# Bulk (node-row) streams moved one loop trip later in a five-engine hand-synchronised graph kernel, with product numbering and stage timings redone

A Trainium2 kernel in raw Bass, reviewed for correctness before it was run.

## The reference

~~~python
import numpy as np
import jax
import jax.numpy as jnp
def _softmax(x, axis=-1):
    return jax.nn.softmax(x, axis=axis)
def _gelu(x):
    return jax.nn.gelu(x, approximate=True)
def _silu(x):
    return jax.nn.silu(x)
def _sigmoid(x):
    return jax.nn.sigmoid(x)
def _layernorm(x, axis=-1, eps=1e-05):
    m = jnp.mean(x, axis=axis, keepdims=True)
    v = jnp.var(x, axis=axis, keepdims=True)
    return (x - m) / jnp.sqrt(v + eps)
def _scatter_add(tgt, idx, src, axis=0):
    return tgt.at[idx].add(src)
def _segment_sum(src, seg, n):
    return jax.ops.segment_sum(src, seg, n)
kernel_name = 'mk_gnn_resnorm_d4_gnn_r64_c321eb'
def setup_inputs(seed: int=0):
    np.random.seed(seed)
    _w = jnp.asarray
    def _rec_inputs():
        import jax
        import jax.numpy as jnp
        _gk = jax.random.key(seed)
        x = -0.0001006 + 1 * jax.random.normal(jax.random.fold_in(_gk, 1), (100000, 48), jnp.float32)
        src = jax.random.randint(jax.random.fold_in(_gk, 2), (25000,), 0, 100000, jnp.int32)
        dst = jax.random.randint(jax.random.fold_in(_gk, 3), (25000,), 0, 100000, jnp.int32)
        _o = jnp.argsort(dst, stable=True)
        src = src[_o]
        dst = dst[_o]
        edge_attr_40 = jax.random.uniform(jax.random.fold_in(_gk, 13), (25000, 40), jnp.float32, 0.0, 1)
        edge_weight = jax.random.uniform(jax.random.fold_in(_gk, 15), (25000,), jnp.float32, 0.0, 0.999999)
        node_type_119 = jax.random.randint(jax.random.fold_in(_gk, 16), (100000,), 0, 119, jnp.int32)
        node_vec = jax.random.uniform(jax.random.fold_in(_gk, 17), (100000,), jnp.float32, 0.0, 1.49999)
        return (x, src, dst, edge_attr_40, edge_weight, node_type_119, node_vec)
    x, src, dst, edge_attr_40, edge_weight, node_type_119, node_vec = _rec_inputs()
    def _L0_gnn_setup():
        import jax, jax.numpy as jnp
        import numpy as np
        NUM_NODES = 100000
        key = jax.random.key(seed)
        k1, k2, k3 = jax.random.split(key, 3)
        x = jax.random.normal(k1, (NUM_NODES, 48), dtype=jnp.float32)
        edge_index = jax.random.randint(k2, (2, 25000), 0, NUM_NODES, dtype=jnp.int64)
        edge_weight = jax.random.uniform(k3, (25000,), dtype=jnp.float32)
        return {'x': x, 'edge_index': edge_index, 'edge_weight': edge_weight}
    _L0_gnn_all = _L0_gnn_setup()
    _L0_gnn_in = {k: v for k, v in _L0_gnn_all.items() if k in ()}
    del _L0_gnn_all
    def _L1_gnn_setup():
        import jax, jax.numpy as jnp
        import numpy as np
        CUTOFF = 6.0
        LN_EPS = 1e-05
        key = jax.random.key(seed)
        ks = jax.random.split(key, 16)
        N, E, H, R, NEL, G = (50000, 12500, 48, 40, 119, 32)
        inp = {'h': jax.random.normal(ks[0], (N, H), jnp.float32), 'edge_index': jax.random.randint(ks[1], (2, E), 0, N, jnp.int64), 'edge_attr': jax.random.uniform(ks[2], (E, R), jnp.float32), 'distances': jax.random.uniform(ks[3], (E,), jnp.float32) * 7.0, 'atom_z': jax.random.randint(ks[4], (N,), 0, NEL, jnp.int64), 'node_mult': jax.random.uniform(ks[5], (N,), jnp.float32) + 0.5, 'batch': jnp.zeros((N,), jnp.int64), 'W1': jax.random.normal(ks[6], (H, R), jnp.float32) / np.sqrt(R), 'b1': jax.random.normal(ks[7], (H,), jnp.float32) * 0.01, 'W2': jax.random.normal(ks[8], (H, H), jnp.float32) / np.sqrt(H), 'b2': jax.random.normal(ks[9], (H,), jnp.float32) * 0.01, 'emb': jax.random.normal(ks[10], (NEL, G), jnp.float32) * 0.01, 'adaptW': jax.random.normal(ks[11], (G, G), jnp.float32) * 0.01, 'gamma': jnp.ones((H,), jnp.float32), 'beta': jnp.zeros((H,), jnp.float32)}
        return inp
    _L1_gnn_all = _L1_gnn_setup()
    _L1_gnn_in = {k: v for k, v in _L1_gnn_all.items() if k in ('W1', 'b1', 'W2', 'b2', 'emb', 'adaptW', 'gamma', 'beta')}
    del _L1_gnn_all
    def _L2_gnn_setup():
        import jax, jax.numpy as jnp
        import numpy as np
        N_NODES = 100000
        N_EDGES = 25000
        D_IN = 48
        D_OUT = 48
        key = jax.random.key(seed)
        k1, k2, k3, k4, k5, k6 = jax.random.split(key, 6)
        inputs = jax.random.normal(k1, (N_NODES, D_IN), dtype=jnp.float32)
        edge_row = jnp.sort(jax.random.randint(k2, (N_EDGES,), 0, N_NODES, dtype=jnp.int64))
        edge_col = jax.random.randint(k3, (N_EDGES,), 0, N_NODES, dtype=jnp.int64)
        edge_val = jax.random.uniform(k4, (N_EDGES,), dtype=jnp.float32)
        std = float(np.sqrt(2.0 / (D_IN + D_OUT)))
        weight = jax.random.normal(k5, (D_IN, D_OUT), dtype=jnp.float32) * std
        bias = jnp.zeros((D_OUT,), dtype=jnp.float32)
        return {'inputs': inputs, 'edge_row': edge_row, 'edge_col': edge_col, 'edge_val': edge_val, 'weight': weight, 'bias': bias}
    _L2_gnn_all = _L2_gnn_setup()
    _L2_gnn_in = {k: v for k, v in _L2_gnn_all.items() if k in ('weight', 'bias')}
    del _L2_gnn_all
    def _L3_gnn_setup():
        import jax, jax.numpy as jnp
        import numpy as np
        N_NODES = 100000
        N_EDGES = 25000
        C_IN = 48
        C_OUT = 48
        key = jax.random.key(seed)
        k_x, k_e, k_w = jax.random.split(key, 3)
        x = jax.random.normal(k_x, (N_NODES, C_IN), dtype=jnp.float32)
        edge_index = jax.random.randint(k_e, (2, N_EDGES), 0, N_NODES, dtype=jnp.int64)
        W = jax.random.normal(k_w, (C_IN, C_OUT), dtype=jnp.float32) * (1.0 / np.sqrt(C_IN))
        b = jnp.zeros((C_OUT,), dtype=jnp.float32)
        return {'x': x, 'edge_index': edge_index, 'W': W, 'b': b}
    _L3_gnn_all = _L3_gnn_setup()
    _L3_gnn_in = {k: v for k, v in _L3_gnn_all.items() if k in ('W', 'b')}
    del _L3_gnn_all
    return {'x': x, 'src': src, 'dst': dst, 'edge_attr_40': edge_attr_40, 'edge_weight': edge_weight, 'node_type_119': node_type_119, 'node_vec': node_vec, 'L1_gnn_W1': _L1_gnn_in['W1'], 'L1_gnn_b1': _L1_gnn_in['b1'], 'L1_gnn_W2': _L1_gnn_in['W2'], 'L1_gnn_b2': _L1_gnn_in['b2'], 'L1_gnn_emb': _L1_gnn_in['emb'], 'L1_gnn_adaptW': _L1_gnn_in['adaptW'], 'L1_gnn_gamma': _L1_gnn_in['gamma'], 'L1_gnn_beta': _L1_gnn_in['beta'], 'L2_gnn_weight': _L2_gnn_in['weight'], 'L2_gnn_bias': _L2_gnn_in['bias'], 'L3_gnn_W': _L3_gnn_in['W'], 'L3_gnn_b': _L3_gnn_in['b']}
def reference(x, src, dst, edge_attr_40, edge_weight, node_type_119, node_vec, L1_gnn_W1, L1_gnn_b1, L1_gnn_W2, L1_gnn_b2, L1_gnn_emb, L1_gnn_adaptW, L1_gnn_gamma, L1_gnn_beta, L2_gnn_weight, L2_gnn_bias, L3_gnn_W, L3_gnn_b):
    import jax
    import jax.numpy as jnp
    def _L0_gnn_ref(x, edge_index, edge_weight):
        import jax, jax.numpy as jnp
        import numpy as np
        NUM_NODES = 100000
        src, dst = (edge_index[0], edge_index[1])
        msgs = x[src] * edge_weight[:, None]
        out = jax.ops.segment_sum(msgs, dst, num_segments=NUM_NODES)
        return out
    def _L1_gnn_ref(h, edge_index, edge_attr, distances, atom_z, node_mult, batch, W1, b1, W2, b2, emb, adaptW, gamma, beta):
        import jax, jax.numpy as jnp
        import numpy as np
        CUTOFF = 6.0
        LN_EPS = 1e-05
        src, dst = (edge_index[0], edge_index[1])
        N = h.shape[0]
        gate = jax.nn.silu(edge_attr @ W1.T + b1) @ W2.T + b2
        ei = emb[atom_z[src]]
        ej = emb[atom_z[dst]]
        adapt_logit = jnp.sum(ei * (ej @ adaptW.T), axis=-1, keepdims=True)
        gate = gate + adapt_logit
        cw = jnp.where(distances < CUTOFF, 0.5 * (jnp.cos(jnp.pi * distances / CUTOFF) + 1.0), 0.0)
        mj = node_mult[dst]
        msg = gate * h[dst] * (cw * mj)[:, None]
        agg = jax.ops.segment_sum(msg, src, num_segments=N)
        tot = jax.ops.segment_sum(mj, src, num_segments=N)
        agg = agg / jnp.clip(tot, 1e-08, None)[:, None]
        x = h + agg
        mu = jnp.mean(x, axis=-1, keepdims=True)
        var = jnp.mean(jnp.square(x - mu), axis=-1, keepdims=True)
        return (x - mu) / jnp.sqrt(var + LN_EPS) * gamma + beta
    def _L2_gnn_ref(inputs, edge_row, edge_col, edge_val, weight, bias):
        import jax, jax.numpy as jnp
        import numpy as np
        N_NODES = 100000
        N_EDGES = 25000
        D_IN = 48
        D_OUT = 48
        msgs = edge_val[:, None] * inputs[edge_col]
        agg = jax.ops.segment_sum(msgs, edge_row, num_segments=N_NODES)
        return agg @ weight + bias
    def _L3_gnn_ref(x, edge_index, W, b):
        import jax, jax.numpy as jnp
        import numpy as np
        N_NODES = 100000
        N_EDGES = 25000
        C_IN = 48
        C_OUT = 48
        N = x.shape[0]
        loops = jnp.arange(N, dtype=edge_index.dtype)
        src = jnp.concatenate([edge_index[0], loops])
        dst = jnp.concatenate([edge_index[1], loops])
        deg = jax.ops.segment_sum(jnp.ones(src.shape, dtype=x.dtype), dst, num_segments=N)
        dinv = jnp.where(deg > 0, jax.lax.rsqrt(deg), 0.0)
        norm = dinv[src] * dinv[dst]
        h = x @ W
        msg = h[src] * norm[:, None]
        out = jax.ops.segment_sum(msg, dst, num_segments=N)
        return out + b
    edge_index = jnp.stack([src, dst])
    batch0 = jnp.zeros((100000,), jnp.int32)
    x = _layernorm(x + _L0_gnn_ref(x, edge_index, edge_weight), axis=-1)
    x = _layernorm(x + _L1_gnn_ref(x, edge_index, edge_attr_40, edge_weight, node_type_119, node_vec, batch0, L1_gnn_W1, L1_gnn_b1, L1_gnn_W2, L1_gnn_b2, L1_gnn_emb, L1_gnn_adaptW, L1_gnn_gamma, L1_gnn_beta), axis=-1)
    x = _layernorm(x + _L2_gnn_ref(x, src, dst, edge_weight, L2_gnn_weight, L2_gnn_bias), axis=-1)
    x = _layernorm(x + _L3_gnn_ref(x, edge_index, L3_gnn_W, L3_gnn_b), axis=-1)
    return x
_drawn_inputs = setup_inputs
def setup_inputs(seed=0):
    import zlib
    import numpy as np
    out = dict(_drawn_inputs(seed))
    spreads = {'L1_gnn_gamma': (1.0, 0.2),
     'L1_gnn_beta': (0.0, 0.1),
     'L2_gnn_bias': (0.0, 0.1),
     'L3_gnn_b': (0.0, 0.1)}
    factors = {'node_vec': 60.682,
     'L1_gnn_b1': 41.931,
     'L1_gnn_b2': 26.089,
     'L1_gnn_emb': 64.0,
     'L1_gnn_adaptW': 64.0,
     'edge_attr_40': 3.23}
    for name, (base, spread) in spreads.items():
        noise = np.random.default_rng([zlib.crc32(name.encode()), seed]).standard_normal(out[name].shape)
        drawn = base * np.exp(spread * noise) if base else spread * noise
        out[name] = jnp.asarray(drawn.astype(out[name].dtype))
    for name, factor in factors.items():
        out[name] = (out[name] * factor).astype(out[name].dtype)
    return out
~~~

## The kernel before

This version passed the check below.

Parts that the change does not touch are left out, as marked.

~~~python
import math
from contextlib import ExitStack, contextmanager
import concourse.bass as bass
from concourse import mybir
P = 128
N, E, D = 100000, 25000, 48
R, TYPES, EMB = 40, 119, 32
BATCH = 14
GROUP = 4
PAIRS = BATCH // 2
TILES = 196
CHUNKS = 56
C = 14
HALF = 7
NODES = P * CHUNKS * C
EDGES = TILES * P
DUMP = GROUP * P
ROWS = NODES + DUMP
TRIPS = 7
BATCHES, GROUPS, BLOCKS = 2, TILES // GROUP // TRIPS, TILES // HALF // TRIPS
BUFFERS = 4
BULK_TRIPS = CHUNKS // BUFFERS
SLOTS = CHUNKS // TRIPS
EPS = 1e-5
W = D + 1
# ... lines 26 to 31 left out
START, START_DMA = 1, 16
TO_SRC = (0, 1, 1, 0)
PER_FIRST = 4
PER = (57, 20, 42, 22, 0)
def product_stages(of, taker):
    return [("turn " + of, "PE", 2.5), ("copy " + of, "ACT", 2), (of, "PE", 4), ("take " + of, taker, 2)]
NORM = [("square", "ACT", 2), ("var", "DVE", 2), ("root", "ACT", 1)]
NORM2 = [("square2", "ACT", 2), ("var2", "DVE", 2), ("root2", "ACT", 1)]
PARTS = [("rest", "DVE", 2), ("part0", "ACT", 1), ("part1", "ACT", 1)]
EDGE_STAGES = ([("message", "DVE", 2), *PARTS],
               [("load", "SP", 0), ("square", "ACT", 1), ("hot", "DVE", 2), ("turn hot", "PE", 2), ("copy hot", "ACT", 2),
                ("look", "PE", 2), ("var", "DVE", 1), ("root", "ACT", 1), ("norm", "DVE", 1), ("logit", "DVE", 3),
                ("message", "DVE", 5), *PARTS],
               [("rescale", "DVE", 4), *NORM, ("norm", "DVE", 2), *product_stages("gamma", "DVE"), *NORM2,
                ("scale", "DVE", 2), *product_stages("weight", "ACT"), *PARTS],
               [("sum", "DVE", 2), *NORM, ("scale", "DVE", 2), *product_stages("weight", "ACT"), *PARTS])
BULK_STAGES = ([],
               [("square", "ACT", 2), ("var", "DVE", 2), ("root", "ACT", 1), ("norm", "DVE", 2), ("store", "ACT", 1)],
               [("rescale", "DVE", 4), *NORM, ("norm", "DVE", 2), *product_stages("gamma", "DVE"), *NORM2,
                ("norm2", "DVE", 2), ("store", "ACT", 1)],
               [("sum", "DVE", 2), *NORM, ("norm", "DVE", 2), *product_stages("weight", "DVE"), ("store", "ACT", 1)],
               [("sum", "DVE", 2), *NORM, ("norm", "DVE", 2), ("store", "ACT", 1)])
LOOK_STAGES = [("hot", "DVE", 2), ("turn hot", "PE", 2), ("copy hot", "ACT", 2), ("look", "PE", 6), ("store", "ACT", 0)]
GROUP_STAGES = [("same", "DVE", 3), ("sums", "PE", 6), ("stage", "ACT", 3), ("add", "Pool", 0)]
LOAD = 7
EDGE_NORMS, BULK_NORMS, EDGE_INPUTS, BULK_INPUTS = (0, 0, 7, 21), (0, 0, 14, 42, 56), (0, 0, 0, 14), (0, 0, 0, 14)
def order(streams):
    timed = []
    for start, kind, slot, stages in streams:
        for name, engine, cost in stages:
            timed.append((start, len(timed), (kind, slot, name, engine)))
            start += cost
    return [x for _, _, x in sorted(timed)]
def groups(trip):
    gap = (trip - 13) / (GROUPS - 1)
    return [(gap * v, "group", v, GROUP_STAGES) for v in range(GROUPS)] + \
        [(gap * v - LOAD, "group", v, [("keys", "SP", 0)]) for v in range(GROUPS)]
def trip_order(layer):
# ... lines 70 to 72 left out
    if layer == 0:
# ... lines 74 to 76 left out
        streams += [(trip, "aim", 0, [("aim", "DVE", 0)])]
        streams += [(trip / BLOCKS * w, "gate", w, [("gate", engine, 0) for engine in ("SP", "PE", "ACT")]) for w in range(BLOCKS)]
        streams += [((trip - length[0]) * u + 4, "look", u, LOOK_STAGES) for u in range(BATCHES)]
    for j in range(SLOTS if layer else 0):
        start = (trip - length[1]) / (SLOTS - 1) * j
        streams += [(start, "bulk", j, BULK_STAGES[layer]), (start - LOAD, "bulk", j, [("load", "SP", 0)])]
    if layer < 3:
        streams += [(trip / SLOTS * j + 2, "start", j, [("start", "SP", 0)]) for j in range(SLOTS)]
    if layer < 4:
        streams += [((trip - length[0]) * u, "edge", u, EDGE_STAGES[layer]) for u in range(BATCHES)]
        streams += [(start * trip, "pull", u, [(str(k), "Pool", 0.38 * trip / PAIRS) for k in range(PAIRS)])
                    for start, u in ((0, 1), (0.55, 0))]
    return order(streams)
TRIP = (60, 55, 92, 75, 50)
ORDERS = [trip_order(layer) for layer in range(5)]
FRESH, LATE = ("edge", "bulk", "count", "aim", "gate", "look", "start"), ("group",)
PRODUCTS = [[x[:3] for x in o if x[2] in ("turn gamma", "turn weight")] for o in ORDERS]
for made, o in zip(PRODUCTS, ORDERS):
    for step_ in ("copy ", "", "take "):
        assert [x[:3] for x in o if x[2] in (step_ + "gamma", step_ + "weight")] == \
            [(kind, k, x.replace("turn ", step_)) for kind, k, x in made]
def product_number(layer, i, kind, k, of):
    return sum(TRIPS * len(PRODUCTS[a]) for a in range(layer)) + len(PRODUCTS[layer]) * i + \
        PRODUCTS[layer].index((kind, k, "turn " + of))
def slot_of_product(layer, kind, k, of):
    return PRODUCTS[layer].index((kind, k, "turn " + of)) % 2
def graph_layers(nc, x, node_mult, node_type, src_rows, dst_rows, src_tiles, dst_tiles, attr_t, weight_tiles,
                 w1_t, b1, w2_t, b2, emb, emb_t, adapt_t, gamma, beta, weight2, bias2, weight3, bias3, out):
    f32, i32, bf16 = mybir.dt.float32, mybir.dt.int32, mybir.dt.bfloat16
    ALU, ACT, AX = mybir.AluOpType, mybir.ActivationFunctionType, mybir.AxisListType
    def dram(name, shape):
        return nc.dram_tensor(name, shape, f32, kind="Internal").ap()
    rows0 = dram("rows0", [NODES, W0])
    table0, table1, table2 = dram("table0", [ROWS, W0]), dram("table1", [ROWS, W1]), dram("table2", [ROWS, W2])
    base3, agg3 = dram("base3", [NODES, D]), dram("agg3", [ROWS, D])
    gates, src_emb = dram("gates", [P, TILES * D]), dram("src_emb", [P, TILES * EMB])
    def by_chunk(t):
        return t[0:NODES, :].rearrange("(p c) w -> p c w", p=P)
    x_c, rows0_c, table0_c, table1_c, table2_c = by_chunk(x), by_chunk(rows0), by_chunk(table0), by_chunk(table1), by_chunk(table2)
    base3_c, agg3_c, out_c = by_chunk(base3), by_chunk(agg3), by_chunk(out)
    ctx = ExitStack()
    with ctx:
        def sb(name, shape, dt=f32):
            return ctx.enter_context(nc.sbuf_tensor(name, shape, dt))
        def sem(name):
            return ctx.enter_context(nc.semaphore(name))
# ... lines 123 to 201 left out
        ps = ctx.enter_context(nc.psum_tensor("ps", [P, 8, 512], f32))
# ... lines 203 to 245 left out
        def _(sync):
            n = [0]
            def const(to, of):
                sync.dma_start(to, of).then_inc(s_const, 16)
                n[0] += 1
            for started in (*bulk_used, *rows_used, *side_used, *s_parts, s_counted, s_hpre, s_same, s_staged, s_summed,
# ... lines 252 to 258 left out
            with sync.Fori(0, BULK_TRIPS) as i:
                for u in range(BUFFERS):
                    sync.wait_ge(bulk_used[u], i + START)
                    sync.dma_start(bin_[:, u, 0:C * D].rearrange("p (c d) -> p c d", d=D),
                                   x_c[:, bass.ds((BUFFERS * i + u) * C, C), :]).then_inc(bulk_in[u], 16)
            sync.wait_ge(s_built, 1)
            const(src_i[:, :], src_tiles)
# ... lines 266 to 296 left out
            for layer in range(5):
# ... lines 298 to 305 left out
                def trip(i, kinds):
                    for kind, k, stage, engine in ORDERS[layer]:
# ... lines 308 to 316 left out
                        elif kind == "count":
                            g = GROUPS * i + k
                            sync.wait_ge(s_counted, (g - 1 if k else g) + START)
                            for h in range(2):
                                sync.dma_start(count_keys[:, k % 2, h, :],
                                               (dst_rows, src_rows)[h][:, bass.ds(g * DUMP, DUMP)].to_broadcast([P, DUMP]))\
                                    .then_inc(count_in[k % 2], 16)
                        elif kind == "gate":
                            j = BLOCKS * i + k
                            sync.wait_ge(s_hpre, (j - 1 if k else j) + START)
                            sync.dma_start(attr_sb[k % 2], attr_t[:, bass.ds(j * (HALF * P), HALF * P)]).then_inc(attr_in[k % 2], 16)
                        elif kind == "edge":
                            sync.wait_ge(side_used[k], i + START)
                            at = 2 * i + k
                            sync.dma_start(gate_in[:, k, :, :].rearrange("p t d -> p (t d)"),
                                           gates[:, bass.ds(at * (BATCH * D), BATCH * D)]).then_inc(side_in[k], 16)
                            sync.dma_start(emb_in[:, k, :, :].rearrange("p t d -> p (t d)"),
                                           src_emb[:, bass.ds(at * (BATCH * EMB), BATCH * EMB)]).then_inc(side_in[k], 16)
                        else:
                            u, ii, at = k % BUFFERS, SLOTS // BUFFERS * i + k // BUFFERS, bass.ds((SLOTS * i + k) * C, C)
                            sync.wait_ge(bulk_used[u], BULK_TRIPS * layer + ii + START)
                            if layer == 4:
                                for h, t in ((0, base3_c), (1, agg3_c)):
                                    sync.dma_start(bin_[:, u, h * C * D:(h + 1) * C * D].rearrange("p (c d) -> p c d", d=D),
                                                   t[:, at, :]).then_inc((bulk_in, bulk_in2)[h][u], 16)
                            else:
                                width = (0, W0, W1, W2)[layer]
                                sync.dma_start(bin_[:, u, 0:C * width].rearrange("p (c w) -> p c w", w=width),
                                               (None, table0_c, table1_c, table2_c)[layer][:, at, :]).then_inc(bulk_in[u], 16)
                if layer == 4:
                    with sync.Fori(0, TRIPS) as i:
                        trip(i, ("bulk",))
                    continue
                if layer == 0:
                    for u in range(BUFFERS):
                        sync.wait_ge(bulk_stored[u], 16 * BULK_TRIPS + START_DMA)
                trip(0, FRESH)
                with sync.Fori(1, TRIPS) as i:
                    trip(i, FRESH + LATE)
                if layer < 3:
                    begin_dump(layer + 1, (table1, table2, agg3)[layer], (W1, W2, D)[layer])
                trip(TRIPS, LATE)
        @block.gpsimd
        def _(pool):
# ... lines 361 to 389 left out
            def pull(layer, i, u, ks):
                table = (rows0, table0, table1, table2)[layer]
                width = (W0, W0, W1, W2)[layer]
                if 0 in ks:
                    key = dst_i if TO_SRC[layer] else src_i
                    pool.wait_ge(rows_used[u], TRIPS * layer + i + START)
                    pool.tensor_copy(row_index[:, u, :], key[:, bass.ds((2 * i + u) * BATCH, BATCH)]).then_inc(index_in[u], 1)
                    pool.wait_ge(index_in[u], TRIPS * layer + i + 1)
                    apart(pool)
                for k in ks:
# ... lines 400 to 402 left out
                    ).then_inc(rows_in[u], 16)
            def group(layer, i, v):
                to = (table0, table1, table2, agg3)[layer]
                first = (0, AGG, AGG, 0)[layer]
# ... lines 407 to 417 left out
            for layer in range(4):
# ... lines 419 to 427 left out
                else:
                    pool.wait_ge(s_copied, 16 * SLOTS)
                def trip(i, last=False):
                    for kind, k, stage, engine in ORDERS[layer]:
# ... lines 432 to 445 left out
        def _(act):
# ... lines 447 to 453 left out
            act.wait_ge(s_const, 16 * 18)
            def group(layer, i, v):
                g = GROUPS * TRIPS * layer + GROUPS * i + v
                width = (W, W, D, D)[layer]
# ... lines 458 to 461 left out
                act.activation(to_add[:, v % 2, 0:GROUP * width], ps_sum[v % 2][:, 0:GROUP * width], ACT.Copy)\
                    .then_inc(s_staged, 1)
            def gate(i, w):
                n = BLOCKS * i + w
                act.wait_ge(s_hpre, n + 1 + START)
# ... lines 467 to 479 left out
            def root(ready, done, n, var, std):
                act.wait_ge(ready, n + 1)
                act.activation(std, var, ACT.Sqrt, bias=eps[:, :], scale=1.0 / D).then_inc(done, 1)
            def turn_copy(n, slot):
                act.wait_ge(s_turned, n + 1)
                if not isinstance(n, int) or n > 1:
                    act.wait_ge(s_prod, n - 1)
                act.activation(turned[0:2 * D, slot, :], ps_turn[slot][0:2 * D, 0:PAIRS * P], ACT.Copy).then_inc(s_turnc, 1)
            def hot_copy(n):
                act.wait_ge(s_hott, n + 1 + START)
                act.wait_ge(s_look, n + START)
                act.activation(hot_turned[0:TYPES, :], ps_hot[0:TYPES, 0:BATCH * P], ACT.Copy).then_inc(s_hotc, 1)
            def edge(layer, i, u, stage):
# ... lines 493 to 503 left out
                    square(e_dev[u], e_sqd[u], n - EDGE_NORMS[2] + 2, sq, dev)
                elif stage == "copy hot":
                    hot_copy(TILES // BATCH + b)
                elif stage in ("root", "root2"):
                    root(e_var[u], e_std[u], n + (stage == "root2"), evar[:, u, :], estd[:, u, :])
                    if layer == 3:
                        act.wait_ge(s_deg[u], i + 1)
                        act.activation(efac[:, u, :], efac[:, u, :], ACT.Sqrt, bias=zero1[:, :]).then_inc(s_degroot[u], 1)
                elif stage in ("copy gamma", "copy weight"):
                    turn_copy(product_number(layer, i, "edge", u, stage[5:]), slot_of_product(layer, "edge", u, stage[5:]))
                elif stage == "take weight":
                    act.wait_ge(s_prod, product_number(layer, i, "edge", u, "weight") + 1)
                    act.wait_ge(s_parts[u], 2 * done + START)
                    act.activation(emsg[:, u, :, 0:D].rearrange("p (q k) d -> p q k d", k=2),
                                   ps_prod[:, 0:PAIRS * P].rearrange("p (q n) -> p q n", n=P)[:, :, 0:2 * D]
                                   .rearrange("p q (k d) -> p q k d", k=2), ACT.Copy).then_inc(s_taken, 1)
                elif stage in ("part0", "part1"):
                    k = int(stage[4])
                    if layer < 2 or k:
                        act.wait_ge((s_msg, s_rest)[k][u], done + 1)
                    else:
                        act.wait_ge(s_taken, product_number(layer, i, "edge", u, "weight") + 1 + START)
                    act.activation(parts[:, tiles, k, :], top_half((emsg, erest)[k][:, u, :, :].rearrange("p t w -> p (t w)"))
                                   .rearrange("p (t w) -> p t w", w=W), ACT.Copy).then_inc(s_parts[u], 1)
            def bulk(layer, i, j, stage):
                u, ii = j % BUFFERS, SLOTS // BUFFERS * i + j // BUFFERS
                n = BULK_NORMS[layer] + ii * (2 if layer == 2 else 1)
                dev, sq = bdev[:, u, :, :], bsq[:, u, :, :]
                if stage == "square" and layer == 1:
                    square(bulk_in[u], b_sqd[u], 16 * (BULK_TRIPS * layer + ii + 1),
                           bin_[:, u, 0:C * W0].rearrange("p (c w) -> p c w", w=W0)[:, :, 0:D], sq)
                elif stage == "square":
                    square(b_dev[u], b_sqd[u], n - BULK_NORMS[2] + 1, dev, sq)
                elif stage == "square2":
                    square(b_dev[u], b_sqd[u], n - BULK_NORMS[2] + 2, sq, dev)
                elif stage in ("root", "root2"):
                    root(b_var[u], b_std[u], n + (stage == "root2"), bvar[:, u, :], bstd[:, u, :])
                elif stage in ("copy gamma", "copy weight"):
                    turn_copy(product_number(layer, i, "bulk", j, stage[5:]), slot_of_product(layer, "bulk", j, stage[5:]))
                elif stage == "store":
                    width = (0, D + 1, D + 1, D, D)[layer]
                    act.wait_ge(bulk_out[u], BULK_TRIPS * layer + ii + 1)
                    act.dma_start((None, table1_c, table2_c, base3_c, out_c)[layer][:, bass.ds((SLOTS * i + j) * C, C), 0:width],
                                  bout[:, u, 0:C * width].rearrange("p (c w) -> p c w", w=width)).then_inc(bulk_stored[u], 16)
            act.wait_ge(s_built, 1)
            act.dma_start(gates[:, 0:D], zeros[:, 0:D]).then_inc(s_gstored, 16)
            act.dma_start(src_emb[:, 0:EMB], zeros[:, 0:EMB]).then_inc(s_estored, 16)
            def look(i, u, stage):
                n = 2 * i + u
                if stage == "copy hot":
                    hot_copy(n)
                else:
# ... lines 556 to 559 left out
                    act.wait_ge(s_looked, n + 1 + START)
                    act.dma_start(src_emb[:, bass.ds(n * (BATCH * EMB), BATCH * EMB)].rearrange("p (t d) -> p t d", d=EMB),
                                  looked).then_inc(s_estored, 16)
            def trip(layer, i, kinds):
                for kind, k, stage, engine in ORDERS[layer]:
                    if kind not in kinds or engine != "ACT":
                        continue
                    if kind == "group":
                        group(layer, i - 1, k)
                    elif kind == "edge":
                        edge(layer, i, k, stage)
                    elif kind == "bulk":
                        bulk(layer, i, k, stage)
                    elif kind == "gate":
                        gate(i, k)
                    else:
                        look(i, k, stage)
            for layer in range(4):
                trip(layer, 0, FRESH)
                with act.Fori(1, TRIPS) as i:
                    trip(layer, i, FRESH + LATE)
                trip(layer, TRIPS, LATE)
                if layer == 0:
                    act.wait_ge(s_ready, 1)
                    act.activation(cw[:, :], cw[:, :], ACT.Sin, bias=half_pi[:, :], scale=-math.pi / 12).then_inc(s_ready, 1)
                    act.wait_ge(s_ready, 2)
                    act.activation(cw[:, :], cw[:, :], ACT.Square).then_inc(s_ready, 1)
            with act.Fori(0, TRIPS) as i:
                trip(4, i, ("bulk",))
            for u in range(BUFFERS):
                act.wait_ge(bulk_stored[u], 16 * BULK_TRIPS * 5 + START_DMA)
        @block.tensor
        def _(pe):
            pe.wait_ge(s_const, 16 * 18)
            pe.wait_ge(s_iota, 1)
            pe.matmul(ps_gate[0:TYPES, 0:EMB], lhsT=embt_sb[:, :], rhs=adapt_sb[:, :], start=True, stop=True)\
                .then_inc(s_adapt, 1)
            pe.wait_ge(s_adapted, 1)
            def gate(i, w):
                n = BLOCKS * i + w
                pe.wait_ge(attr_in[w % 2], 16 * (BLOCKS // 2 * i + w // 2 + 1))
                pe.wait_ge(s_hid, n + START)
                apart(pe)
                for k in range(2):
                    last = pe.matmul(ps_hidden[0:D, k * 512:k * 512 + HALF * P // 2], lhsT=w1_sb[:, :],
                                     rhs=attr_sb[w % 2][:, k * HALF * P // 2:(k + 1) * HALF * P // 2], start=True, stop=True)
                last.then_inc(s_hpre, 1)
                pe.wait_ge(s_hid, n + 1 + START)
                pe.wait_ge(s_gate, n + START)
                for k in range(HALF):
                    last = pe.matmul(ps_gate[:, k * D:(k + 1) * D], lhsT=hidden[0:D + 1, k * P:(k + 1) * P],
                                     rhs=w2_sb[:, :], start=True, stop=True)
                last.then_inc(s_gpre, 1)
            def group(layer, i, v):
                g = GROUPS * TRIPS * layer + GROUPS * i + v
                width = (W, W, D, D)[layer]
                for u in range(2):
                    if v == u * BATCH // GROUP:
                        pe.wait_ge(s_parts[u], 2 * (TRIPS * layer + i + 1) + START)
                pe.wait_ge(s_same, g + 1 + START)
                pe.wait_ge(s_staged, (g - 1 if v else g) + START)
                for to in range(GROUP):
                    for of in range(GROUP):
# ... lines 623 to 629 left out
            def turn_hot(n):
                pe.wait_ge(s_hot, n + 1)
                pe.wait_ge(s_hotc, n + START)
                for t in range(BATCH):
                    last = pe.transpose(ps_hot[0:TYPES, t * P:(t + 1) * P], onehot[:, t, :], ident_b[:, :])
                last.then_inc(s_hott, 1)
            def look(n, table):
                pe.wait_ge(s_hotc, n + 1 + START)
                pe.wait_ge(s_looked, n + START)
                for t in range(BATCH):
                    for k in range(3):
                        last = pe.matmul(ps_look[:, t * EMB:(t + 1) * EMB], lhsT=hot_turned[0:TYPES, t * P:(t + 1) * P],
                                         rhs=table[:, k, :], start=(k == 0), stop=(k == 2))
                last.then_inc(s_look, 1)
            def turn(n, slot, of):
                if not isinstance(n, int) or n > 1:
                    pe.wait_ge(s_turnc, n - 1)
                for q in range(PAIRS):
                    last = pe.transpose(ps_turn[slot][0:2 * D, q * P:(q + 1) * P], of[:, q * 2 * D:(q + 1) * 2 * D], ident[:, :])
                last.then_inc(s_turned, 1)
            def product(n, slot, weights, rows_):
                pe.wait_ge(s_turnc, n + 1)
                pe.wait_ge(s_taken, n + START)
                for q in range(PAIRS):
                    last = pe.matmul(ps_prod[:, q * P:q * P + 2 * D], lhsT=turned[0:rows_, slot, q * P:(q + 1) * P],
                                     rhs=weights[:, :], start=True, stop=True)
                last.then_inc(s_prod, 1)
            def trip(layer, i, kinds):
                for kind, k, stage, engine in ORDERS[layer]:
                    if kind not in kinds or engine != "PE":
                        continue
                    if kind == "group":
                        group(layer, i - 1, k)
                    elif kind == "gate":
                        gate(i, k)
                    elif stage == "turn hot":
                        turn_hot(TILES // BATCH * layer + 2 * i + k)
                    elif stage == "look":
                        look(TILES // BATCH * layer + 2 * i + k, (emb_parts, adapted_parts)[layer])
                    else:
                        of = stage.split()[-1]
                        n, slot = product_number(layer, i, kind, k, of), slot_of_product(layer, kind, k, of)
                        if stage == of:
                            if of == "gamma":
                                product(n, slot, wide_gamma, 2 * D + 1)
                            else:
                                product(n, slot, (wide2, wide3)[layer - 2], 2 * D)
                        elif kind == "edge":
                            pe.wait_ge(e_input[k], EDGE_INPUTS[layer] + (2 * i + (of == "weight") if layer == 2 else i) + 1)
                            turn(n, slot, edev[:, k, :, :].rearrange("p t d -> p (t d)"))
                        else:
                            u = k % BUFFERS
                            pe.wait_ge(b_input[u], BULK_INPUTS[layer] + SLOTS // BUFFERS * i + k // BUFFERS + 1)
                            turn(n, slot, bdev[:, u, :, :].rearrange("p c d -> p (c d)"))
            for layer in range(4):
                trip(layer, 0, FRESH)
                with pe.Fori(1, TRIPS) as i:
                    trip(layer, i, FRESH + LATE)
                trip(layer, TRIPS, LATE)
        @block.vector
        def _(dve):
            class Steps:
# ... lines 692 to 698 left out
            @contextmanager
            def loop(first, end, per):
                with dve.Fori(first, end) as i:
                    step.base, step.k, step.i, step.per = step.base + step.k - first * per, 0, i, per
# ... lines 703 to 722 left out
            with loop(0, BULK_TRIPS, PER_FIRST) as i:
                for u in range(BUFFERS):
# ... lines 725 to 732 left out
                    dve.tensor_copy(o[:, :, MULT:MULT + 1], mult_c[:, at, :])
                    dve.tensor_copy(o[:, :, TYPE:TYPE + 1], type_c[:, at, :]).then_inc(bulk_out[u], 1)
            dve.wait_ge(s_const, 16 * 18)
            dve.wait_ge(s_iota, 1)
# ... lines 737 to 761 left out
            same_key = (dst_f, src_f, src_f, dst_f)
            def count(i, v):
                g = GROUPS * i + v
                per = 4 if v % 2 == 0 else 3
# ... lines 766 to 775 left out
                dve.wait_ge(s_counted, g + 1 + START)
            def group(layer, i, v):
                g = GROUPS * TRIPS * layer + GROUPS * i + v
                per = 4 if v % 2 == 0 else 3
                before = TRIPS * per * 16 * layer
                dve.wait_ge(key_in[v % 2], before + i * (per * 16) + (v // 2 + 1) * 16)
                dve.wait_ge(s_summed, (g - 1 if v else g) + START)
                for j in range(GROUP):
# ... lines 784 to 802 left out
            def rescale(row, dev, fac, k, ready):
                step(dve.tensor_scalar(fac, column(row, TOT), 1e-8, None, ALU.max))
                step(dve.reciprocal(fac, fac))
                step(dve.tensor_tensor(dev, row[:, :, AGG:AGG + D], over(fac, k), ALU.mult))
                dve.tensor_tensor(dev, dev, row[:, :, 0:D], ALU.add).then_inc(ready, 1)
            def edge(layer, i, u, stage):
                b = 2 * i + u
                width = (W0, W0, W1, W2)[layer]
# ... lines 811 to 818 left out
                if stage == "rest":
# ... lines 820 to 822 left out
                    else:
                        dve.wait_ge(s_taken, product_number(layer, i, "edge", u, "weight") + 1 + START)
                        dve.wait_ge(s_parts[u], 2 * done + START)
                    dve.tensor_tensor(flat_rest, flat_msg, top_half(flat_msg), ALU.subtract).then_inc(s_rest[u], 1)
# ... lines 827 to 837 left out
                elif stage == "sum":
                    dve.tensor_tensor(dev, row[:, :, 0:D], row[:, :, AGG:AGG + D], ALU.add).then_inc(e_dev[u], 1)
                    step(dve.tensor_scalar(fac2, dst_deg[:, tiles], 1.0, None, ALU.add))
                    dve.scalar_tensor_tensor(fac, column(row, DEG), 1.0, fac2, ALU.add, ALU.mult).then_inc(s_deg[u], 1)
                elif stage in ("var", "var2"):
                    variance(e_sqd[u], n + (stage == "var2"), dev if stage == "var2" else sq, var, e_var[u])
# ... lines 844 to 850 left out
                elif stage == "take gamma":
                    m = product_number(layer, i, "edge", u, "gamma")
                    dve.wait_ge(s_prod, m + 1)
                    dve.tensor_tensor(by_pair(sq), pairs(ps_prod), by_pair(row[:, :, 0:D]), ALU.add).then_inc(s_taken, 1)
                    dve.wait_ge(s_taken, m + 1 + START)
                    dve.tensor_copy(fac2, std).then_inc(e_dev[u], 1)
# ... lines 857 to 874 left out
                elif stage == "message" and layer == 1:
# ... lines 876 to 882 left out
                    dve.wait_ge(rows_used[u], done + 1 + START)
                    dve.tensor_tensor(dev, gate, over(fac, BATCH), ALU.mult).then_inc(side_used[u], 1)
                    dve.wait_ge(side_used[u], i + 1 + START)
                    step(dve.reduce_sum(fac2, dev, AX.X))
                    dve.scalar_tensor_tensor(msg[:, :, 0:D], over(fac2, BATCH), -1.0 / D, dev, ALU.mult, ALU.add)\
                        .then_inc(s_msg[u], 1)
            def bulk(layer, i, j, stage):
# ... lines 890 to 898 left out
                if stage in ("rescale", "sum"):
# ... lines 900 to 902 left out
                    elif layer == 3:
                        step(dve.tensor_scalar(fac, column(row, DEG), 1.0, None, ALU.add))
                        step(dve.reciprocal(fac, fac))
                        dve.tensor_tensor(dev, row[:, :, 0:D], row[:, :, AGG:AGG + D], ALU.add).then_inc(b_dev[u], 1)
                    else:
                        dve.wait_ge(bulk_in2[u], 16 * (ii + 1))
                        dve.wait_ge(bulk_out[u], done)
                        sums = bin_[:, u, C * D:2 * C * D].rearrange("p (c d) -> p c d", d=D)
                        dve.tensor_tensor(dev, row, sums, ALU.add).then_inc(b_dev[u], 1)
                elif stage in ("var", "var2"):
                    variance(b_sqd[u], n + (stage == "var2"), dev if stage == "var2" else sq, var, b_var[u])
                elif stage == "norm":
# ... lines 915 to 921 left out
                        dve.tensor_copy(fac, std).then_inc(bulk_used[u], 1)
                    elif layer == 2:
                        inverse(std, b_std[u], n)
                        dve.tensor_tensor(dev, dev, over(std, C), ALU.mult).then_inc(b_input[u], 1)
                    else:
                        inverse(std, b_std[u], n, free)
                        to, signal = (dev, b_input[u]) if layer == 3 else (o, bulk_out[u])
                        dve.tensor_tensor(to, dev, over(std, C), ALU.mult).then_inc(signal, 1)
                elif stage == "take gamma":
                    m = product_number(layer, i, "bulk", j, "gamma")
                    dve.wait_ge(s_prod, m + 1)
                    dve.tensor_tensor(by_pair(sq), pairs(ps_prod), by_pair(row[:, :, 0:D]), ALU.add).then_inc(s_taken, 1)
                    dve.wait_ge(bulk_stored[u], 16 * done + START_DMA)
                    dve.wait_ge(s_taken, m + 1 + START)
                    dve.tensor_copy(o[:, :, D:D + 1], row[:, :, DEG:DEG + 1]).then_inc(b_dev[u], 1)
                elif stage == "norm2":
                    inverse(std, b_std[u], n + 1, free)
                    dve.tensor_tensor(o[:, :, 0:D], sq, over(std, C), ALU.mult).then_inc(bulk_out[u], 1)
                elif stage == "take weight":
                    m = product_number(layer, i, "bulk", j, "weight")
                    dve.wait_ge(bulk_stored[u], 16 * done + START_DMA)
                    dve.wait_ge(s_prod, m + 1)
                    scale = fac.rearrange("p (q k a) -> p q k a", k=2, a=1).to_broadcast([P, PAIRS, 2, D])
                    dve.tensor_tensor(by_pair(o), pairs(ps_prod), scale, ALU.mult).then_inc(s_taken, 1)
                    dve.wait_ge(s_taken, m + 1 + START)
                    dve.tensor_tensor(o, o, dev, ALU.add).then_inc(bulk_out[u], 1)
            def aim(i):
                at = bass.ds(i * (GROUPS * GROUP), GROUPS * GROUP)
                for key, seen, to in ((dst_f, dst_seen, dst_to), (src_f, src_seen, src_to)):
                    tmp = seen_tmp[:, 0:GROUPS * GROUP]
                    step(dve.tensor_scalar(seen[:, at], seen[:, at], 1.0, None, ALU.min))
                    step(dve.tensor_tensor(tmp, dump_row[:, at], key[:, at], ALU.subtract))
                    step(dve.tensor_tensor(tmp, tmp, seen[:, at], ALU.mult))
                    step(dve.tensor_tensor(to[:, at], key[:, at], tmp, ALU.add))
            def trip(layer, i, kinds):
                for kind, k, stage, engine in ORDERS[layer]:
                    if kind not in kinds or engine != "DVE":
                        continue
                    if kind == "group":
                        group(layer, i - 1, k)
                    elif kind == "edge":
                        edge(layer, i, k, stage)
                    elif kind == "bulk":
                        bulk(layer, i, k, stage)
                    elif kind == "count":
                        count(i, k)
                    elif kind == "aim":
                        aim(i)
                    else:
                        dve.wait_ge(rows_used[k], i + 1 + START)
                        hot(2 * i + k, src_type[:, bass.ds((2 * i + k) * BATCH, BATCH)].rearrange("p (t a) -> p t a", a=1))
            for layer in range(4):
                if layer == 1:
                    dve.wait_ge(s_gate, TILES // HALF + START)
                    dve.wait_ge(s_ready, 3)
                trip(layer, 0, FRESH)
                with loop(1, TRIPS, PER[layer]) as i:
                    trip(layer, i, FRESH + LATE)
                trip(layer, TRIPS, LATE)
            with loop(0, TRIPS, PER[4]) as i:
                trip(4, i, ("bulk",))
_PADDED = EDGES - E
def kernel(x, src, dst, edge_attr_40, edge_weight, node_type_119, node_vec, L1_gnn_W1, L1_gnn_b1, L1_gnn_W2,
           L1_gnn_b2, L1_gnn_emb, L1_gnn_adaptW, L1_gnn_gamma, L1_gnn_beta, L2_gnn_weight, L2_gnn_bias,
           L3_gnn_W, L3_gnn_b):
    import numpy as np
    import concourse.bacc as bacc
    from concourse.bass_utils import run_bass_kernel_spmd
    def padded(a, n):
        out = np.zeros((n, *a.shape[1:]), a.dtype)
        out[:len(a)] = a
        return out
    def edge_keys(a):
# ... lines 995 to 1012 left out
    args = {n: nc.dram_tensor(n, a.shape, mybir.dt.from_np(a.dtype), kind="ExternalInput").ap() for n, a in arrays.items()}
    out = nc.dram_tensor("out", [NODES, D], mybir.dt.float32, kind="ExternalOutput").ap()
# ... lines 1015 to 1018 left out
~~~

## The change

The change moves the per-node "bulk" work of layers 1 to 3 from the trip it belongs to into the next loop trip, next to the group sums, so that the first trip of a layer holds no bulk work and the drain trip has more work. Trip numbering inside the bulk code becomes `i - 1`. The shared transpose/product pipeline is renumbered for a short first trip and a short last trip. The planned trip lengths and the cost of `sums` are retuned, which reorders each engine's static program.

~~~diff
--- before.py
+++ after.py
@@ -51,9 +51,9 @@
                 ("norm2", "DVE", 2), ("store", "ACT", 1)],
                [("sum", "DVE", 2), *NORM, ("norm", "DVE", 2), *product_stages("weight", "DVE"), ("store", "ACT", 1)],
                [("sum", "DVE", 2), *NORM, ("norm", "DVE", 2), ("store", "ACT", 1)])
 LOOK_STAGES = [("hot", "DVE", 2), ("turn hot", "PE", 2), ("copy hot", "ACT", 2), ("look", "PE", 6), ("store", "ACT", 0)]
-GROUP_STAGES = [("same", "DVE", 3), ("sums", "PE", 6), ("stage", "ACT", 3), ("add", "Pool", 0)]
+GROUP_STAGES = [("same", "DVE", 3), ("sums", "PE", 9), ("stage", "ACT", 3), ("add", "Pool", 0)]
 LOAD = 7
 EDGE_NORMS, BULK_NORMS, EDGE_INPUTS, BULK_INPUTS = (0, 0, 7, 21), (0, 0, 14, 42, 56), (0, 0, 0, 14), (0, 0, 0, 14)
 def order(streams):
     timed = []
@@ -86,21 +86,26 @@
         streams += [((trip - length[0]) * u, "edge", u, EDGE_STAGES[layer]) for u in range(BATCHES)]
         streams += [(start * trip, "pull", u, [(str(k), "Pool", 0.38 * trip / PAIRS) for k in range(PAIRS)])
                     for start, u in ((0, 1), (0.55, 0))]
     return order(streams)
-TRIP = (60, 55, 92, 75, 50)
+TRIP = (55, 65, 86, 65, 50)
 ORDERS = [trip_order(layer) for layer in range(5)]
-FRESH, LATE = ("edge", "bulk", "count", "aim", "gate", "look", "start"), ("group",)
+FRESH, LATE = ("edge", "count", "aim", "gate", "look", "start"), ("group", "bulk")
 PRODUCTS = [[x[:3] for x in o if x[2] in ("turn gamma", "turn weight")] for o in ORDERS]
 for made, o in zip(PRODUCTS, ORDERS):
     for step_ in ("copy ", "", "take "):
         assert [x[:3] for x in o if x[2] in (step_ + "gamma", step_ + "weight")] == \
             [(kind, k, x.replace("turn ", step_)) for kind, k, x in made]
-def product_number(layer, i, kind, k, of):
-    return sum(TRIPS * len(PRODUCTS[a]) for a in range(layer)) + len(PRODUCTS[layer]) * i + \
-        PRODUCTS[layer].index((kind, k, "turn " + of))
-def slot_of_product(layer, kind, k, of):
-    return PRODUCTS[layer].index((kind, k, "turn " + of)) % 2
+def products_of_trip(layer, t):
+    return [x for x in PRODUCTS[layer] if not isinstance(t, int) or x[0] in (LATE if t == TRIPS else FRESH if t == 0 else FRESH + LATE)]
+def product_number(layer, t, kind, k, of):
+    here = products_of_trip(layer, t)
+    before = sum(TRIPS * len(PRODUCTS[a]) for a in range(layer))
+    if not (isinstance(t, int) and t == 0):
+        before += len(products_of_trip(layer, 0)) + len(PRODUCTS[layer]) * (t - 1)
+    return before + here.index((kind, k, "turn " + of))
+def slot_of_product(layer, t, kind, k, of):
+    return products_of_trip(layer, t).index((kind, k, "turn " + of)) % 2
 def graph_layers(nc, x, node_mult, node_type, src_rows, dst_rows, src_tiles, dst_tiles, attr_t, weight_tiles,
                  w1_t, b1, w2_t, b2, emb, emb_t, adapt_t, gamma, beta, weight2, bias2, weight3, bias3, out):
     f32, i32, bf16 = mybir.dt.float32, mybir.dt.int32, mybir.dt.bfloat16
     ALU, ACT, AX = mybir.AluOpType, mybir.ActivationFunctionType, mybir.AxisListType
@@ -332,9 +337,9 @@
                                            gates[:, bass.ds(at * (BATCH * D), BATCH * D)]).then_inc(side_in[k], 16)
                             sync.dma_start(emb_in[:, k, :, :].rearrange("p t d -> p (t d)"),
                                            src_emb[:, bass.ds(at * (BATCH * EMB), BATCH * EMB)]).then_inc(side_in[k], 16)
                         else:
-                            u, ii, at = k % BUFFERS, SLOTS // BUFFERS * i + k // BUFFERS, bass.ds((SLOTS * i + k) * C, C)
+                            u, ii, at = k % BUFFERS, SLOTS // BUFFERS * (i - 1) + k // BUFFERS, bass.ds((SLOTS * (i - 1) + k) * C, C)
                             sync.wait_ge(bulk_used[u], BULK_TRIPS * layer + ii + START)
                             if layer == 4:
                                 for h, t in ((0, base3_c), (1, agg3_c)):
                                     sync.dma_start(bin_[:, u, h * C * D:(h + 1) * C * D].rearrange("p (c d) -> p c d", d=D),
@@ -343,9 +348,9 @@
                                 width = (0, W0, W1, W2)[layer]
                                 sync.dma_start(bin_[:, u, 0:C * width].rearrange("p (c w) -> p c w", w=width),
                                                (None, table0_c, table1_c, table2_c)[layer][:, at, :]).then_inc(bulk_in[u], 16)
                 if layer == 4:
-                    with sync.Fori(0, TRIPS) as i:
+                    with sync.Fori(1, TRIPS + 1) as i:
                         trip(i, ("bulk",))
                     continue
                 if layer == 0:
                     for u in range(BUFFERS):
@@ -509,9 +514,9 @@
                     if layer == 3:
                         act.wait_ge(s_deg[u], i + 1)
                         act.activation(efac[:, u, :], efac[:, u, :], ACT.Sqrt, bias=zero1[:, :]).then_inc(s_degroot[u], 1)
                 elif stage in ("copy gamma", "copy weight"):
-                    turn_copy(product_number(layer, i, "edge", u, stage[5:]), slot_of_product(layer, "edge", u, stage[5:]))
+                    turn_copy(product_number(layer, i, "edge", u, stage[5:]), slot_of_product(layer, i, "edge", u, stage[5:]))
                 elif stage == "take weight":
                     act.wait_ge(s_prod, product_number(layer, i, "edge", u, "weight") + 1)
                     act.wait_ge(s_parts[u], 2 * done + START)
                     act.activation(emsg[:, u, :, 0:D].rearrange("p (q k) d -> p q k d", k=2),
@@ -538,9 +543,9 @@
                     square(b_dev[u], b_sqd[u], n - BULK_NORMS[2] + 2, sq, dev)
                 elif stage in ("root", "root2"):
                     root(b_var[u], b_std[u], n + (stage == "root2"), bvar[:, u, :], bstd[:, u, :])
                 elif stage in ("copy gamma", "copy weight"):
-                    turn_copy(product_number(layer, i, "bulk", j, stage[5:]), slot_of_product(layer, "bulk", j, stage[5:]))
+                    turn_copy(product_number(layer, i + 1, "bulk", j, stage[5:]), slot_of_product(layer, i + 1, "bulk", j, stage[5:]))
                 elif stage == "store":
                     width = (0, D + 1, D + 1, D, D)[layer]
                     act.wait_ge(bulk_out[u], BULK_TRIPS * layer + ii + 1)
                     act.dma_start((None, table1_c, table2_c, base3_c, out_c)[layer][:, bass.ds((SLOTS * i + j) * C, C), 0:width],
@@ -568,9 +573,9 @@
                         group(layer, i - 1, k)
                     elif kind == "edge":
                         edge(layer, i, k, stage)
                     elif kind == "bulk":
-                        bulk(layer, i, k, stage)
+                        bulk(layer, i - 1, k, stage)
                     elif kind == "gate":
                         gate(i, k)
                     else:
                         look(i, k, stage)
@@ -583,9 +588,9 @@
                     act.wait_ge(s_ready, 1)
                     act.activation(cw[:, :], cw[:, :], ACT.Sin, bias=half_pi[:, :], scale=-math.pi / 12).then_inc(s_ready, 1)
                     act.wait_ge(s_ready, 2)
                     act.activation(cw[:, :], cw[:, :], ACT.Square).then_inc(s_ready, 1)
-            with act.Fori(0, TRIPS) as i:
+            with act.Fori(1, TRIPS + 1) as i:
                 trip(4, i, ("bulk",))
             for u in range(BUFFERS):
                 act.wait_ge(bulk_stored[u], 16 * BULK_TRIPS * 5 + START_DMA)
         @block.tensor
@@ -667,9 +672,9 @@
                     elif stage == "look":
                         look(TILES // BATCH * layer + 2 * i + k, (emb_parts, adapted_parts)[layer])
                     else:
                         of = stage.split()[-1]
-                        n, slot = product_number(layer, i, kind, k, of), slot_of_product(layer, kind, k, of)
+                        n, slot = product_number(layer, i, kind, k, of), slot_of_product(layer, i, kind, k, of)
                         if stage == of:
                             if of == "gamma":
                                 product(n, slot, wide_gamma, 2 * D + 1)
                             else:
@@ -678,9 +683,9 @@
                             pe.wait_ge(e_input[k], EDGE_INPUTS[layer] + (2 * i + (of == "weight") if layer == 2 else i) + 1)
                             turn(n, slot, edev[:, k, :, :].rearrange("p t d -> p (t d)"))
                         else:
                             u = k % BUFFERS
-                            pe.wait_ge(b_input[u], BULK_INPUTS[layer] + SLOTS // BUFFERS * i + k // BUFFERS + 1)
+                            pe.wait_ge(b_input[u], BULK_INPUTS[layer] + SLOTS // BUFFERS * (i - 1) + k // BUFFERS + 1)
                             turn(n, slot, bdev[:, u, :, :].rearrange("p c d -> p (c d)"))
             for layer in range(4):
                 trip(layer, 0, FRESH)
                 with pe.Fori(1, TRIPS) as i:
@@ -927,9 +932,9 @@
                         inverse(std, b_std[u], n, free)
                         to, signal = (dev, b_input[u]) if layer == 3 else (o, bulk_out[u])
                         dve.tensor_tensor(to, dev, over(std, C), ALU.mult).then_inc(signal, 1)
                 elif stage == "take gamma":
-                    m = product_number(layer, i, "bulk", j, "gamma")
+                    m = product_number(layer, i + 1, "bulk", j, "gamma")
                     dve.wait_ge(s_prod, m + 1)
                     dve.tensor_tensor(by_pair(sq), pairs(ps_prod), by_pair(row[:, :, 0:D]), ALU.add).then_inc(s_taken, 1)
                     dve.wait_ge(bulk_stored[u], 16 * done + START_DMA)
                     dve.wait_ge(s_taken, m + 1 + START)
@@ -937,9 +942,9 @@
                 elif stage == "norm2":
                     inverse(std, b_std[u], n + 1, free)
                     dve.tensor_tensor(o[:, :, 0:D], sq, over(std, C), ALU.mult).then_inc(bulk_out[u], 1)
                 elif stage == "take weight":
-                    m = product_number(layer, i, "bulk", j, "weight")
+                    m = product_number(layer, i + 1, "bulk", j, "weight")
                     dve.wait_ge(bulk_stored[u], 16 * done + START_DMA)
                     dve.wait_ge(s_prod, m + 1)
                     scale = fac.rearrange("p (q k a) -> p q k a", k=2, a=1).to_broadcast([P, PAIRS, 2, D])
                     dve.tensor_tensor(by_pair(o), pairs(ps_prod), scale, ALU.mult).then_inc(s_taken, 1)
@@ -961,9 +966,9 @@
                         group(layer, i - 1, k)
                     elif kind == "edge":
                         edge(layer, i, k, stage)
                     elif kind == "bulk":
-                        bulk(layer, i, k, stage)
+                        bulk(layer, i - 1, k, stage)
                     elif kind == "count":
                         count(i, k)
                     elif kind == "aim":
                         aim(i)
@@ -977,9 +982,9 @@
                 trip(layer, 0, FRESH)
                 with loop(1, TRIPS, PER[layer]) as i:
                     trip(layer, i, FRESH + LATE)
                 trip(layer, TRIPS, LATE)
-            with loop(0, TRIPS, PER[4]) as i:
+            with loop(1, TRIPS + 1, PER[4]) as i:
                 trip(4, i, ("bulk",))
 _PADDED = EDGES - E
 def kernel(x, src, dst, edge_attr_40, edge_weight, node_type_119, node_vec, L1_gnn_W1, L1_gnn_b1, L1_gnn_W2,
            L1_gnn_b2, L1_gnn_emb, L1_gnn_adaptW, L1_gnn_gamma, L1_gnn_beta, L2_gnn_weight, L2_gnn_bias,
~~~

## The check

The check is the build for the chip, then a run in the instruction-level simulator with its race detector on. The run must end, and the outputs must be finite and agree with the reference within bounds. The ways it can end:

A. it passes
B. a data race: two accesses to the same memory (SBUF, PSUM or DRAM) that nothing orders, a PSUM bank conflict among them
C. a semaphore race: a wait that different increments can meet, or an increment or clear that is not ordered with a wait and can change what the wait sees
D. deadlock or hang: instructions wait on each other for ever, whether the build finds the cycle, the simulator stops, or the run times out
E. NaN or inf turns up in an output or on the way
F. wrong values: finite, but they differ from the reference by more than the check allows
G. a read of memory that was never written or still holds another tile's data, or an access out of bounds
H. the build refuses the kernel: no space, an operand or instruction that the hardware rules do not allow, or a check of the builder such as low-precision accumulation
I. the chip stops the program with an error

## The review, before the run

**Product numbering (riskiest).** PE, ACT and DVE share `s_turned`, `s_turnc`, `s_prod` and `s_taken`, so all must agree on `n`.
- Layer 2 has 4 edge and 8 bulk products per trip. Trip 0 takes n = 0..3, trips 1..6 start at 4 + 12(t-1), and trip 7 takes 76..83. The total is 84 = 7*12, which is layer 3's base.
- Layer 3 has 2 + 8. Trip 0 takes 84 and 85, the loop starts at 86 + 10(t-1), and trip 7 takes 146..153.
- Every trip starts on an even number, so `index % 2` still alternates `ps_turn` and `turned` slots. The guards `s_turnc >= n - 1` and `s_prod >= n - 1` therefore protect the right slot. An odd fresh count would have broken this; 4 and 2 do not.
- Bulk callers on ACT and DVE receive `i - 1` and pass `i + 1` back. PE passes its own `i`. Edge callers pass `i` everywhere. All agree.

**Bulk counts.** SP uses `SLOTS // BUFFERS * (i - 1) + k // BUFFERS`, PE's `b_input` wait has the same shift, and ACT and DVE shift at the call. Each buffer still sees ii = 0..13 per layer. Layer 4 runs `Fori(1, TRIPS + 1)` on SP, ACT and DVE, so chunks 0..55 are covered and no slice leaves the tensor.

**DVE step counter.** The loop body still contains every kind, so `PER` is unchanged. `step.base + step.k - first * per` absorbs the different trip 0, and `PER[4]` is 0.

**Order asserts.** Every product has the same offsets (turn, +2.5, +4.5, +8.5). The only exact ties are bulk 0 and edge 0, at 11 in layer 2 and 9 in layer 3. Both start from 0 and the list index breaks them alike, so the asserts hold.

**Deadlock from the new order.**
- A bulk buffer returns after four slots. In layer 2 the spacing is (86-29.5)/7 = 8.07, so 32.3 for four, against `norm2` at 26.5. In layer 3, 4*6.36 = 25.4 against `take weight` at 17.5. DVE never meets item j before it has finished j-4.
- In layer 2 the SP load now sits at 25.3, ahead of the release at 26.5, so SP stalls. A later group key on SP is needed by DVE only 7 units after its slot, past that release. No cycle forms.
- Close products in layer 2 are 27.14 (bulk) and 28.5 (edge weight). PE stalls at 33 for the DVE take at 35.64. The next turn is at 35.21 and its copy at 37.71, so nothing DVE needs first is behind the stall. The ties, 51.36/54 and layer 3's 47.14/50.5/53.5 close the same way.
- With `sums` at 9 the tightest group gap is 7 (layer 0). Stage v is at 7v+12, before sums v+2 at 7v+17; add v at 7v+15 is before stage v+2 at 7v+26.

**DRAM between layers.** In layers 1 to 3, bulk stores columns `0:width` while group adds go to `AGG` or to `agg3`, so the later stores do not overlap the adds. The next layer's pulls and loads need all of `bulk_stored`. Those waits are in omitted lines, but the total is unchanged and the final stores needed an explicit wait before too. `begin_dump` now precedes bulk loads on SP, but it targets the next layer's table.

**PSUM across layers.** Layer 2 now begins with edge products. PE's tail groups of layer 1 wait on `s_parts`, which follows DVE's `logit`, and `look` waits on `s_hotc`. Earlier readers of any shared banks are ordered.

**Numerics and dtypes.** Arithmetic and the order of accumulation are unchanged.

**Least trusted place:** the static engine order in layer 2 at trip length 86, where SP and PE wait for planned-later work.

A 0.88, B 0.03, C 0.01, D 0.05, E 0.003, F 0.01, G 0.004, H 0.012, I 0.001

Forecast: A

## The result

The version passed the check.

## Which parts matter

Each of these was run through the same check:

- the change without its part at lines 55 to 92 (from `GROUP_STAGES = [("same", "DVE", 3), ("sums", "PE", 6), ("stage", "ACT"`) of the kernel before: was refused by the build ("IndexError: For AP AP { tensor: Py(0x7f94e6b0fc40), offset: Int(0), ap: BoxedI64Pairs([[40768, 128], [52, 784], [1, 52]]), const_val: None, runtime_checks: RuntimeChecks(None), dep_tracking_offset: None }, index DynSlice for dimension 1 may be out of range: dim.start bounded by [Some(-112), -112] may be negative. This range may be overly conservative - you can refine it with nc.s_assert_within/ge/le() /   line 1020, in kernel: graph_layers(nc, out=out, **args) /   line 250, in graph_layers: @block.sync")
- the change without its part at lines 98 to 347 (from `def product_number(layer, i, kind, k, of):`) of the kernel before: was refused by the build ("IndexError: For AP AP { tensor: Py(0x7f6099d47b00), offset: Int(0), ap: BoxedI64Pairs([[40768, 128], [52, 784], [1, 52]]), const_val: None, runtime_checks: RuntimeChecks(None), dep_tracking_offset: None }, index DynSlice(start=784, size=14, step=1), with start_max=784, for dimension 1 is out of range [0, 784). This range may be overly conservative - you can refine it with nc.s_assert_within/ge/le() /   line 1015, in kernel: graph_layers(nc, out=out, **args) /   line 245, in graph_layers: @block.sync")
- the change without its part at lines 682 to 931 (from `pe.wait_ge(b_input[u], BULK_INPUTS[layer] + SLOTS // BUFFERS * i + k /`) of the kernel before: deadlocked ("DeadlockException: Deadlock detected! / simulate(): machine quiescent with 6 timeline(s) still parked — deadlock: /   core 0 I-15224: parked on SemWait { wait: SyncWait { sync_type: semaphore, id: 181, ant_name: Some("bulk_deviation_1"), wait_mode: sem_ge_reg, wait_value: None, wait_reg: Some("DVE_tmp_15135") }, receive_overhead_ns: 7 }")

## Why

The bulk stream now runs one trip later on SP, ACT, PE and DVE. It passes because all four shift by the same amount and still count each item once.

**Addresses and ranges.** SP uses `(SLOTS * (i - 1) + k) * C`. With `SLOTS` = 8 and `C` = 14, trips 1 to 7 give starts 0 to 770, which fits 784. Two runs with a part left out confirm that the kind lists and this line belong together.
- With "bulk" left in `FRESH`, trip 0 gives (8*(-1)+0)*14 = -112. That is the bound the build printed.
- With the old address and the new lists, the drain trip gives 8*7*14 = 784. That is the start the build refused.

**Product numbers.** `turn`, `turn_copy`, `product` and the takes share `s_turned`, `s_turnc`, `s_prod` and `s_taken`, so all must agree on `n`.
- Layer 2 has 4 edge and 8 bulk products a trip. Trip 0 takes 0..3, trip t of the loop starts at 4 + 12(t-1), and the drain takes 76..83. Layer 3 starts at 84 and ends at 153.
- ACT and DVE call bulk with `i - 1` and hand `product_number` back `i + 1`. PE keeps its own trip.
- The module-level asserts compare the full order of turn, copy, product and take. Removing one kind from all four lists keeps them equal, so the shorter first and last trips are covered too.

**Slots.** `products_of_trip(layer, t).index(...) % 2` restarts at 0 each trip. The counts 4, 12, 8 and 2, 10, 8 are all even, so slots alternate across trip boundaries. The guards `pe.wait_ge(s_turnc, n - 1)` and `act.wait_ge(s_prod, n - 1)` protect a slot last used by product n-2. An odd count would put neighbouring products in one slot, which those guards do not cover (not run).

**PE's input wait.** `SLOTS // BUFFERS * (i - 1)` makes layer 2, trip 1, bulk item 0 wait for `b_input[0]` to reach 1. The third run restored `SLOTS // BUFFERS * i` here and, in the same part, DVE's old gamma number. By the code, PE would then wait for 3.
- DVE raises `b_input[0]` in "norm" for items 0 and 4, which is two in trip 1. The third comes in trip 2.
- On PE, bulk item 0's turn (n = 4) precedes edge 0's turn (n = 5). Both are planned at 11, and the bulk streams are added to the list first.
- On DVE, edge 0's "take gamma" in trip 1 waits for `s_prod` to reach 6 and precedes every trip 2 step. PE has completed only products 0..3.

DVE therefore cannot reach the third increment, and PE cannot reach the edge product. The run did deadlock. Its message prints one of six parked timelines, on `bulk_deviation_1`, whose declaration is left out. It does not show which of the two reverted lines stopped the machine first.

**Loop counters.** `step.base + step.k - first * per` absorbs the shorter trip 0, and the loop body keeps every kind, so `PER` is unchanged. Layer 4 moves to 1..7 on SP, ACT and DVE together.

**Not settled.** The second run stopped in the SP block, so it never tested the product renumbering by itself. The retimed `TRIP` and the cost of 9 for `sums` were not run separately, and nothing shown measures speed. What orders late bulk stores against the next layer's pulls lies partly in lines left out. The pass under the race detector is the evidence there.

## On a chip

No chip run is shown, so whether the kernel runs to status 0 there, and whether the new order is faster, stays open. The waits are on counts rather than on time, so the order that the printed waits impose on the product pipeline does not depend on engine speed. The Trainium skill's page "PSUM — Partial Sum Buffer" says two engines meeting at the same time in one bank and quadrant raise an error and can leave wrong data. The check's race detector covers PSUM bank conflicts and reported none for the whole kernel, the lines left out included; no chip run shown confirms it.

## The review in hindsight

The forecast was right. The deciding step was the product table per trip (0..3, then 4 + 12(t-1), then 76..83) together with the remark that every trip starts on an even number. It went beyond checking that each index got `i - 1`, and reached the shared counters and slot parity. The check that PE "has the same shift" on `b_input` covers one of the two lines in the part whose removal deadlocked, and the remark that bulk callers "pass `i + 1` back" covers the other.

Two closings are weaker than they read. The "release at 26.5" for a layer 2 buffer depends on where `bulk_used` is raised. The printed `inverse(std, b_std[u], n + 1, free)` in "norm2" suggests that it is there, but `free` and `inverse` are defined in lines left out. The order asserts were closed from the equal offsets and the two ties, at 11 and 9, which speaks for the full trip. The further point, that filtering kinds out of equal lists leaves them equal for the short trips, was not stated.

## What to carry to other kernels

When one stream of a software pipeline moves to a later trip, list every place that turns the trip number into an address, a wait value or a product number, and check that all of them shift together. Here two of the partial versions left a slice out of range and were refused by the build, and one passed the build and deadlocked. Where several streams share a numbered pipeline, recount the numbers for the short first trip, the loop and the short last trip, and check that the slot parity is continuous across them.
